# A change to a kernel

A Trainium2 kernel in raw Bass. Each change is traced through the code before it is run; then its result is given, and at the end why.

## The inputs

From the reference program:

~~~python
kernel_name = 'mk_rec_standalone_d1_rec_r8_fbc810'
_drawn_inputs = setup_inputs
def setup_inputs(seed: int=0):
    np.random.seed(seed)
    _w = jnp.asarray
    def _rec_inputs():
        import jax
        import jax.numpy as jnp
        _rk = jax.random.key(seed)
        r_target_key = -0.00154741 + 1.00114 * jax.random.normal(jax.random.fold_in(_rk, 1), (512, 64), jnp.float32)
        r_item_keys = -0.00010897 + 0.999902 * jax.random.normal(jax.random.fold_in(_rk, 2), (512, 200, 64), jnp.float32)
        r_item_values = 0.000157846 + 1.00013 * jax.random.normal(jax.random.fold_in(_rk, 3), (512, 200, 64), jnp.float32)
        r_mask = jax.random.randint(jax.random.fold_in(_rk, 4), (512, 200), 0, 2, jnp.int32)
        return (r_target_key, r_item_keys, r_item_values, r_mask)
    r_target_key, r_item_keys, r_item_values, r_mask = _rec_inputs()
    def _L0_rec_setup():
        import jax, jax.numpy as jnp
        import numpy as np
        B, L, D = (512, 200, 64)
        key = jax.random.key(seed)
        ks = jax.random.split(key, 7)
        target_key = jax.random.normal(ks[0], (B, D), dtype=jnp.float32)
        item_keys = jax.random.normal(ks[1], (B, L, D), dtype=jnp.float32)
        item_values = jax.random.normal(ks[2], (B, L, D), dtype=jnp.float32)
        mask = jax.random.randint(ks[3], (B, L), 0, 2, dtype=jnp.int32)
        scale = 1.0 / np.sqrt(D)
        W_target = jax.random.uniform(ks[4], (D, D), jnp.float32, -scale, scale)
        W_item = jax.random.uniform(ks[5], (D, D), jnp.float32, -scale, scale)
        W_value = jax.random.uniform(ks[6], (D, D), jnp.float32, -scale, scale)
        return {'target_key': target_key, 'item_keys': item_keys, 'item_values': item_values, 'mask': mask, 'W_target': W_target, 'W_item': W_item, 'W_value': W_value}
    _L0_rec_all = _L0_rec_setup()
    _L0_rec_in = {k: v for k, v in _L0_rec_all.items() if k in ('W_target', 'W_item', 'W_value')}
    del _L0_rec_all
    return {'r_target_key': r_target_key, 'r_item_keys': r_item_keys, 'r_item_values': r_item_values, 'r_mask': r_mask, 'L0_rec_W_target': _L0_rec_in['W_target'], 'L0_rec_W_item': _L0_rec_in['W_item'], 'L0_rec_W_value': _L0_rec_in['W_value']}
def setup_inputs(seed=0):
    import zlib
    import numpy as np
    out = dict(_drawn_inputs(seed))
    spreads = {}
    factors = {}
    for name, (base, spread) in spreads.items():
        noise = np.random.default_rng([zlib.crc32(name.encode()), seed]).standard_normal(out[name].shape)
        drawn = base * np.exp(spread * noise) if base else spread * noise
        out[name] = jnp.asarray(drawn.astype(out[name].dtype))
    for name, factor in factors.items():
        out[name] = (out[name] * factor).astype(out[name].dtype)
    return out
~~~

## The kernel

This version passes the check below.

~~~python
from contextlib import ExitStack
import concourse.bass as bass
from concourse import mybir
ALU = mybir.AluOpType
ACT = mybir.ActivationFunctionType
F32 = mybir.dt.float32
AX_X = mybir.AxisListType.X
P = 128
GRP = 4
GU = P // GRP
PAIRS = GU // 2
NT = 4
PAIRS_T = PAIRS // NT
FULL = 128
HALF = 64
EIGHTH = 8
HALVES = PAIRS // 2
HALVES_T = HALVES // NT
PITCH = GU + 2
PITCH_H = GU + 4
MASKED = 1.0e8
def masked_attention_kernel(nc, w_query, targets, w_value_cols, mask_rows, keys, values, out):
    B, D = out.shape
    L = mask_rows.shape[2]
    NBLK = B // P
    KB = L
    VB = 2 * D
    N_FULL = PAIRS_T * GRP
    N_HALF = HALVES_T * GRP
    KCOLS = N_FULL * KB
    VCOLS = (N_FULL + N_HALF + 1) * VB
    assert FULL + HALF + EIGHTH == L and 2 * D == P and B % P == 0
    CUT = N_FULL * VB
    out_blocks = out.rearrange("(n u) d -> n u d", u=P)
    with ExitStack() as ctx:
        def sb(name, shape, dt=F32):
            return ctx.enter_context(nc.sbuf_tensor(name, shape, dt))
        def psum(name, shape):
            return ctx.enter_context(nc.psum_tensor(name, shape, F32))
        def sem(name):
            return ctx.enter_context(nc.semaphore(name))
        key_ring = sb("key_ring", [P, NT, KCOLS])
        value_ring = sb("value_ring", [P, NT, VCOLS])
        w_query_sb = sb("w_query_sb", [D, 2, D])
        targets_sb = sb("targets_sb", [D, B])
        w_value_t = sb("w_value_t", [D, D])
        w_both = sb("w_both", [D, 2 * D])
        mask_sb = sb("mask_sb", [P, NBLK, L], mask_rows.dtype)
        mask_bias = sb("mask_bias", [P, NBLK, L])
        ident = sb("ident", [P, P])
        own_pair = sb("own_pair", [P, PAIRS, 2])
        pick = sb("pick", [P, 2, P])
        sta_query = sb("sta_query", [P, GRP, PAIRS, PITCH])
        sta_full = sb("sta_full", [P, GRP, PAIRS, PITCH])
        sta_half = sb("sta_half", [P, GRP, HALVES, PITCH_H])
        sta_eighth = sb("sta_eighth", [P, GRP, PAIRS, 2])
        biased = sb("biased", [P, L])
        neg_max = sb("neg_max", [P, 1])
        expd = sb("expd", [P, L])
        half_twice = sb("half_twice", [P, 2, HALF])
        eighth_again = sb("eighth_again", [P, PAIRS, EIGHTH])
        exp_sum = sb("exp_sum", [P, NBLK])
        inv_sum = sb("inv_sum", [P, NBLK])
        context = sb("context", [P, 2, D])
        context_t = sb("context_t", [D, P])
        result = sb("result", [P, NBLK, D])
        ps_query = psum("ps_query", [P, B])
        ps_scores = psum("ps_scores", [P, 512])
        ps_turn_full = psum("ps_turn_full", [P, 512])
        ps_turn_rest = psum("ps_turn_rest", [P, 512])
        ps_context = psum("ps_context", [P, 512])
        ps_small = psum("ps_small", [P, 512])
        ps_full_t = ps_turn_full[:, 0:P]
        ps_half_t = ps_turn_rest[:, 0:P]
        ps_eighth_t = ps_turn_rest[:, P:2 * P]
        ps_w_both = ps_small[0:D, 256:256 + 2 * D]
        ps_context_t = ps_small[0:D, 0:P]
        ps_project = ps_small[:, P:P + D]
        s_w_query = sem("s_w_query")
        s_targets = sem("s_targets")
        s_w_value = sem("s_w_value")
        s_mask = sem("s_mask")
        s_key = [sem(f"s_key{s}") for s in range(NT)]
        s_value = [sem(f"s_value{s}") for s in range(NT)]
        s_value_rest = sem("s_value_rest")
        s_key_used = sem("s_key_used")
        s_value_used = sem("s_value_used")
        s_fill = sem("s_fill")
        s_ident = sem("s_ident")
        s_pick = sem("s_pick")
        s_own = sem("s_own")
        s_query_zero = sem("s_query_zero")
        s_full_zero = sem("s_full_zero")
        s_half_zero = sem("s_half_zero")
        s_both = sem("s_both")
        s_both_copied = sem("s_both_copied")
        s_query = sem("s_query")
        s_sta_even = sem("s_sta_even")
        s_sta_odd = sem("s_sta_odd")
        s_mask_bias = sem("s_mask_bias")
        s_biased = sem("s_biased")
        s_neg_max = sem("s_neg_max")
        s_exp = sem("s_exp")
        s_half_twice = sem("s_half_twice")
        s_eighth_again = sem("s_eighth_again")
        s_inv_sum = sem("s_inv_sum")
        s_turn_full = sem("s_turn_full")
        s_turn_rest = sem("s_turn_rest")
        s_sta_full = sem("s_sta_full")
        s_sta_rest = sem("s_sta_rest")
        s_context = sem("s_context")
        s_context_t = sem("s_context_t")
        s_context_t_copied = sem("s_context_t_copied")
        s_project = sem("s_project")
        s_result = sem("s_result")
        s_stored = sem("s_stored")
        block = ctx.enter_context(nc.Block())
        @block.sync
        def _(sp):
            for n in range(NBLK):
                for s in range(NT):
                    if n > 0:
                        sp.wait_ge(s_key_used, NT * (n - 1) + s + 1)
                    sp.dma_start(key_ring[:, s, :], keys[n * NT + s]).then_inc(s_key[s], 16)
                for s in range(NT):
                    if n > 0:
                        sp.wait_ge(s_value_used, NT * (n - 1) + s + 1)
                    tile = values[n * NT + s]
                    if n == NBLK - 1 and s == NT - 1:
                        sp.dma_start(value_ring[:, s, 0:CUT], tile[:, 0:CUT]).then_inc(s_value[s], 16)
                        sp.dma_start(value_ring[:, s, CUT:], tile[:, CUT:]).then_inc(s_value_rest, 16)
                    else:
                        sp.dma_start(value_ring[:, s, :], tile).then_inc(s_value[s], 16)
        @block.gpsimd
        def _(pool):
            nc.gpsimd.memset(ident[:], 0.0).then_inc(s_fill, 1)
            pool.wait_ge(s_fill, 1)
            nc.gpsimd.affine_select(out=ident[:], in_=ident[:], compare_op=ALU.not_equal, fill=1.0, base=0,
                                    pattern=[[-1, P]], channel_multiplier=1).then_inc(s_ident, 1)
            nc.gpsimd.memset(own_pair[:], 1.0).then_inc(s_fill, 1)
            pool.wait_ge(s_fill, 2)
            nc.gpsimd.affine_select(out=own_pair[:], in_=own_pair[:], compare_op=ALU.is_ge, fill=0.0, base=0,
                                    pattern=[[-EIGHTH, PAIRS], [0, 2]], channel_multiplier=1).then_inc(s_fill, 1)
            pool.wait_ge(s_fill, 3)
            nc.gpsimd.affine_select(out=own_pair[:], in_=own_pair[:], compare_op=ALU.is_ge, fill=0.0,
                                    base=EIGHTH - 1, pattern=[[EIGHTH, PAIRS], [0, 2]],
                                    channel_multiplier=-1).then_inc(s_own, 1)
            nc.gpsimd.memset(sta_full[:], 0.0).then_inc(s_full_zero, 1)
            nc.gpsimd.memset(sta_half[:], 0.0).then_inc(s_half_zero, 1)
            nc.gpsimd.memset(pick[:], 0.0).then_inc(s_fill, 1)
            pool.wait_ge(s_fill, 4)
            for e in range(2):
                nc.gpsimd.affine_select(out=pick[:, e, e::2], in_=pick[:, e, e::2], compare_op=ALU.not_equal,
                                        fill=1.0, base=-e, pattern=[[-2, P // 2]],
                                        channel_multiplier=1).then_inc(s_pick, 1)
            for n in range(NBLK):
                pool.wait_ge(s_exp, n + 1)
                if n > 0:
                    pool.wait_ge(s_turn_rest, n)
                nc.gpsimd.tensor_copy(half_twice[:], expd[:, FULL:FULL + HALF].unsqueeze(1).to_broadcast([P, 2, HALF])) \
                    .then_inc(s_half_twice, 1)
        @block.scalar
        def _(act):
            act.dma_start(w_query_sb[:], w_query).then_inc(s_w_query, 16)
            act.dma_start(targets_sb[:], targets).then_inc(s_targets, 16)
            act.dma_start(mask_sb[:], mask_rows).then_inc(s_mask, 16)
            act.dma_start(w_value_t[:], w_value_cols).then_inc(s_w_value, 16)
            act.wait_ge(s_both, 1)
            nc.scalar.mul(w_both[:], ps_w_both, float(D) ** -0.5).then_inc(s_both_copied, 1)
            def place_odd_queries(n):
                if n == 0:
                    act.wait_ge(s_query_zero, 1)
                    act.wait_ge(s_query, 1)
                else:
                    act.wait_ge(s_query, 2)
                    act.wait_ge(s_key_used, NT * n)
                users = ps_query[D:P, n * P:(n + 1) * P].rearrange("p (g i e) -> p g i e", g=GRP, e=2)
                nc.scalar.copy(sta_query[D:P, :, :, 1], users[:, :, :, 1]).then_inc(s_sta_odd, 1)
            def exponentials(n):
                act.wait_ge(s_neg_max, n + 1)
                if n > 0:
                    act.wait_ge(s_turn_full, n)
                    act.wait_ge(s_half_twice, n)
                    act.wait_ge(s_eighth_again, n)
                nc.scalar.activation(expd[:], biased[:], ACT.Exp, bias=neg_max[:, 0:1], scale=1.0,
                                     accum_out=exp_sum[:, n:n + 1]).then_inc(s_exp, 1)
            def place_full(n):
                if n == 0:
                    act.wait_ge(s_full_zero, 1)
                act.wait_ge(s_turn_full, n + 1)
                nc.scalar.copy(sta_full[:, :, :, 0:2], ps_full_t.rearrange("p (g i e) -> p g i e", g=GRP, e=2)) \
                    .then_inc(s_sta_full, 1)
            def turn_context(n):
                act.wait_ge(s_context_t, n + 1)
                nc.scalar.copy(context_t[:], ps_context_t).then_inc(s_context_t_copied, 1)
            def finish(n):
                act.wait_ge(s_project, n + 1)
                act.wait_ge(s_inv_sum, n + 1)
                nc.scalar.activation(result[:, n, :], ps_project, ACT.Copy, scale=inv_sum[:, n:n + 1]) \
                    .then_inc(s_result, 1)
                act.wait_ge(s_result, n + 1)
                act.dma_start(out_blocks[n], result[:, n, :]).then_inc(s_stored, 16)
            place_odd_queries(0)
            for n in range(NBLK):
                if n > 0:
                    turn_context(n - 1)
                    finish(n - 1)
                exponentials(n)
                place_full(n)
                if n < NBLK - 1:
                    place_odd_queries(n + 1)
            turn_context(NBLK - 1)
            finish(NBLK - 1)
            act.wait_ge(s_stored, 16 * NBLK)
        @block.vector
        def _(dve):
            nc.vector.memset(sta_query[:], 0.0).then_inc(s_query_zero, 1)
            def place_even_queries(n):
                if n == 0:
                    dve.wait_ge(s_query_zero, 1)
                    dve.wait_ge(s_query, 1)
                else:
                    dve.wait_ge(s_query, 2)
                    dve.wait_ge(s_key_used, NT * n)
                users = ps_query[0:D, n * P:(n + 1) * P].rearrange("p (g i e) -> p g i e", g=GRP, e=2)
                nc.vector.tensor_copy(sta_query[0:D, :, :, 0], users[:, :, :, 0]).then_inc(s_sta_even, 1)
            def shift(n):
                dve.wait_ge(s_key_used, NT * (n + 1))
                if n == 0:
                    dve.wait_ge(s_mask_bias, 1)
                else:
                    dve.wait_ge(s_exp, n)
                nc.vector.tensor_tensor(biased[:], ps_scores[:, 0:L], mask_bias[:, n, :], ALU.add) \
                    .then_inc(s_biased, 1)
                dve.wait_ge(s_biased, n + 1)
                nc.vector.tensor_reduce(neg_max[:], biased[:], AX_X, ALU.max, negate=True).then_inc(s_neg_max, 1)
            def repeat_eighth(n):
                dve.wait_ge(s_exp, n + 1)
                if n > 0:
                    dve.wait_ge(s_turn_rest, n)
                nc.vector.tensor_copy(eighth_again[:],
                                      expd[:, FULL + HALF:L].unsqueeze(1).to_broadcast([P, PAIRS, EIGHTH])) \
                    .then_inc(s_eighth_again, 1)
            def place_rest(n):
                if n == 0:
                    dve.wait_ge(s_half_zero, 1)
                    dve.wait_ge(s_own, 1)
                dve.wait_ge(s_turn_rest, n + 1)
                halves = ps_half_t.rearrange("p (g h e) -> p g h e", g=GRP, e=4)
                nc.vector.tensor_copy(sta_half[0:HALF, :, :, 0:2], halves[0:HALF, :, :, 0:2]).then_inc(s_sta_rest, 1)
                nc.vector.tensor_copy(sta_half[HALF:P, :, :, 2:4], halves[HALF:P, :, :, 2:4]).then_inc(s_sta_rest, 1)
                nc.vector.tensor_tensor(
                    sta_eighth[:].rearrange("p g i e -> p g (i e)"), ps_eighth_t.rearrange("p (g m) -> p g m", g=GRP),
                    own_pair[:].rearrange("p i e -> p (i e)").unsqueeze(1).to_broadcast([P, GRP, GU]),
                    ALU.mult).then_inc(s_sta_rest, 1)
            def invert_sum(n):
                dve.wait_ge(s_exp, n + 1)
                nc.vector.reciprocal(inv_sum[:, n:n + 1], exp_sum[:, n:n + 1]).then_inc(s_inv_sum, 1)
            def take_context(n):
                dve.wait_ge(s_value_used, NT * (n + 1))
                if n > 0:
                    dve.wait_ge(s_context_t, n)
                nc.vector.tensor_copy(context[:], ps_context[:, 0:VB].rearrange("p (e d) -> p e d", e=2)) \
                    .then_inc(s_context, 1)
            place_even_queries(0)
            dve.wait_ge(s_mask, 16)
            nc.vector.tensor_scalar(mask_bias[:], mask_sb[:], -1.0, MASKED, ALU.add, ALU.mult).then_inc(s_mask_bias, 1)
            for n in range(NBLK):
                shift(n)
                repeat_eighth(n)
                place_rest(n)
                invert_sum(n)
                if n < NBLK - 1:
                    place_even_queries(n + 1)
                take_context(n)
        @block.tensor
        def _(pe):
            pe.wait_ge(s_w_query, 16)
            nc.tensor.matmul(ps_w_both, w_query_sb[:, 0, :],
                             w_query_sb[:, 1, :].unsqueeze(1).to_broadcast([D, 2, D]),
                             start=True, stop=True).then_inc(s_both, 1)
            pe.wait_ge(s_both_copied, 1)
            pe.wait_ge(s_targets, 16)
            nc.tensor.matmul(ps_query[:, 0:P], w_both[:], targets_sb[:, 0:P], start=True, stop=True) \
                .then_inc(s_query, 1)
            def window(sta, pitch, g, i):
                return sta[:, g].rearrange("p i c -> p (i c)")[:, i * GU:(i + 1) * GU]
            def score(n, s):
                pe.wait_ge(s_key[s], 16 * (n + 1))
                if s == 0:
                    pe.wait_ge(s_sta_even, n + 1)
                    pe.wait_ge(s_sta_odd, n + 1)
                    if n > 0:
                        pe.wait_ge(s_biased, n)
                for k in range(PAIRS_T):
                    for g in range(GRP):
                        c = (k * GRP + g) * KB
                        last = nc.tensor.matmul(
                            ps_scores[g * GU:(g + 1) * GU, 0:L], window(sta_query, PITCH, g, s * PAIRS_T + k),
                            key_ring[:, s, c:c + KB], start=s == 0 and k == 0,
                            stop=s == NT - 1 and k == PAIRS_T - 1)
                last.then_inc(s_key_used, 1)
            def turn_weights(n):
                if n == 0:
                    pe.wait_ge(s_ident, 1)
                pe.wait_ge(s_exp, n + 1)
                nc.tensor.transpose(ps_full_t, expd[:, 0:FULL], ident[:]).then_inc(s_turn_full, 1)
                if n > 0:
                    pe.wait_ge(s_sta_rest, 3 * n)
                pe.wait_ge(s_half_twice, n + 1)
                nc.tensor.transpose(ps_half_t, half_twice[:].rearrange("p r l -> p (r l)"), ident[:])
                pe.wait_ge(s_eighth_again, n + 1)
                nc.tensor.transpose(ps_eighth_t, eighth_again[:].rearrange("p r l -> p (r l)"), ident[:]) \
                    .then_inc(s_turn_rest, 1)
            def weigh(n, s):
                pe.wait_ge(s_value[s], 16 * (n + 1))
                if s == 0:
                    pe.wait_ge(s_sta_full, n + 1)
                    if n > 0:
                        pe.wait_ge(s_context, n)
                for k in range(PAIRS_T):
                    for g in range(GRP):
                        c = (k * GRP + g) * VB
                        nc.tensor.matmul(ps_context[g * GU:(g + 1) * GU, 0:VB],
                                         window(sta_full, PITCH, g, s * PAIRS_T + k), value_ring[:, s, c:c + VB],
                                         start=s == 0 and k == 0, stop=False)
                if s == 0:
                    pe.wait_ge(s_sta_rest, 3 * (n + 1))
                if n == NBLK - 1 and s == NT - 1:
                    pe.wait_ge(s_value_rest, 16)
                c = (N_FULL + N_HALF) * VB
                nc.tensor.matmul(ps_context[s * GU:(s + 1) * GU, 0:VB],
                                 sta_eighth[:, s].rearrange("p i e -> p (i e)"), value_ring[:, s, c:c + VB],
                                 start=False, stop=False)
                for k in range(HALVES_T):
                    for g in range(GRP):
                        c = (N_FULL + k * GRP + g) * VB
                        last = nc.tensor.matmul(
                            ps_context[g * GU:(g + 1) * GU, 0:VB], window(sta_half, PITCH_H, g, s * HALVES_T + k),
                            value_ring[:, s, c:c + VB], start=False, stop=s == NT - 1 and k == HALVES_T - 1)
                last.then_inc(s_value_used, 1)
            def pick_context(n):
                if n == 0:
                    pe.wait_ge(s_pick, 2)
                pe.wait_ge(s_context, n + 1)
                nc.tensor.matmul(ps_context_t, context[:, 0, :], pick[:, 0, :], start=True, stop=False)
                nc.tensor.matmul(ps_context_t, context[:, 1, :], pick[:, 1, :], start=False, stop=True) \
                    .then_inc(s_context_t, 1)
            def project(n):
                if n == 0:
                    pe.wait_ge(s_w_value, 16)
                else:
                    pe.wait_ge(s_result, n)
                pe.wait_ge(s_context_t_copied, n + 1)
                nc.tensor.matmul(ps_project, context_t[:], w_value_t[:], start=True, stop=True).then_inc(s_project, 1)
            for n in range(NBLK):
                for s in range(NT):
                    score(n, s)
                    if n == 0 and s == 0:
                        nc.tensor.matmul(ps_query[:, P:B], w_both[:], targets_sb[:, P:B], start=True, stop=True) \
                            .then_inc(s_query, 1)
                    if n > 0 and s == 0:
                        pick_context(n - 1)
                    if n > 0 and s == 1:
                        project(n - 1)
                turn_weights(n)
                for s in range(NT):
                    weigh(n, s)
            pick_context(NBLK - 1)
            project(NBLK - 1)
def kernel(**inputs):
    import numpy as np
    import concourse.bacc as bacc
    from concourse.bass_utils import run_bass_kernel_spmd
    target, mask = np.asarray(inputs["r_target_key"]), np.asarray(inputs["r_mask"])
    B, L = mask.shape
    D = target.shape[1]
    NBLK = B // P
    tiles = NBLK * NT
    k = np.asarray(inputs["r_item_keys"]).reshape(NBLK, GRP, NT, PAIRS_T, 2, L, D)
    k = k.transpose(0, 2, 4, 6, 3, 1, 5).reshape(tiles, P, PAIRS_T * GRP * L)
    v = np.asarray(inputs["r_item_values"]).reshape(NBLK, GRP, PAIRS, 2, L, D)
    full = v[..., 0:FULL, :].reshape(NBLK, GRP, NT, PAIRS_T, 2, FULL, D)
    full = full.transpose(0, 2, 5, 3, 1, 4, 6).reshape(tiles, P, PAIRS_T * GRP * 2 * D)
    half = v[..., FULL:FULL + HALF, :].reshape(NBLK, GRP, NT, HALVES_T, 2, 2, HALF, D)
    half = half.transpose(0, 2, 4, 6, 3, 1, 5, 7).reshape(tiles, P, HALVES_T * GRP * 2 * D)
    eighth = v[..., FULL + HALF:L, :].transpose(0, 1, 2, 4, 3, 5).reshape(tiles, P, 2 * D)
    arrays = {
        "w_query": np.stack([inputs["L0_rec_W_target"], inputs["L0_rec_W_item"]], axis=1),
        "targets": target.T,
        "w_value_cols": np.asarray(inputs["L0_rec_W_value"]).T,
        "mask_rows": mask.reshape(NBLK, P, L).transpose(1, 0, 2),
        "keys": k,
        "values": np.concatenate([full, half, eighth], axis=2),
    }
    arrays = {name: np.ascontiguousarray(a) for name, a in arrays.items()}
    nc = bacc.Bacc("TRN2", target_bir_lowering=False, num_devices=1)
    args = [nc.dram_tensor(name, a.shape, mybir.dt.from_np(a.dtype), kind="ExternalInput").ap()
            for name, a in arrays.items()]
    out = nc.dram_tensor("out", target.shape, F32, kind="ExternalOutput").ap()
    masked_attention_kernel(nc, *args, out)
    r = run_bass_kernel_spmd(nc, [arrays], core_ids=[0])
    return r.results[0]["out"]
~~~

## The check

Each version is built for the chip and then run in the instruction-level simulator with its race detector on. The run must end, and the outputs must be finite and agree with the reference within bounds. A version can fail by a data race, a semaphore race, a deadlock, NaN or inf, wrong values, a read of memory that it has not written, or a refusal by the build. The simulator fills memory that was never written with NaN and refuses most reads of bytes that still belong to an earlier tile.

## Change 1, to the kernel above

~~~diff
--- before.py
+++ after.py
@@ -30,7 +30,9 @@
     KCOLS = N_FULL * KB
     VCOLS = (N_FULL + N_HALF + 1) * VB
     assert FULL + HALF + EIGHTH == L and 2 * D == P and B % P == 0
-    CUT = N_FULL * VB
+    HALF_AT = VB
+    FULL_AT = HALF_AT + N_HALF * VB
+    CUTS = (1, 3, PAIRS_T)
     out_blocks = out.rearrange("(n u) d -> n u d", u=P)
     with ExitStack() as ctx:
         def sb(name, shape, dt=F32):
@@ -43,13 +45,13 @@
         value_ring = sb("value_ring", [P, NT, VCOLS])
         w_query_sb = sb("w_query_sb", [D, 2, D])
         targets_sb = sb("targets_sb", [D, B])
-        w_value_t = sb("w_value_t", [D, D])
+        w_value_twice = sb("w_value_twice", [P, D])
         w_both = sb("w_both", [D, 2 * D])
         mask_sb = sb("mask_sb", [P, NBLK, L], mask_rows.dtype)
         mask_bias = sb("mask_bias", [P, NBLK, L])
         ident = sb("ident", [P, P])
         own_pair = sb("own_pair", [P, PAIRS, 2])
-        pick = sb("pick", [P, 2, P])
+        own_parity = sb("own_parity", [P, PAIRS * GRP, 2])
         sta_query = sb("sta_query", [P, GRP, PAIRS, PITCH])
         sta_full = sb("sta_full", [P, GRP, PAIRS, PITCH])
         sta_half = sb("sta_half", [P, GRP, HALVES, PITCH_H])
@@ -61,8 +63,8 @@
         eighth_again = sb("eighth_again", [P, PAIRS, EIGHTH])
         exp_sum = sb("exp_sum", [P, NBLK])
         inv_sum = sb("inv_sum", [P, NBLK])
-        context = sb("context", [P, 2, D])
-        context_t = sb("context_t", [D, P])
+        context = sb("context", [P, 2 * D])
+        context_t = sb("context_t", [P, P])
         result = sb("result", [P, NBLK, D])
         ps_query = psum("ps_query", [P, B])
         ps_scores = psum("ps_scores", [P, 512])
@@ -74,7 +76,7 @@
         ps_half_t = ps_turn_rest[:, 0:P]
         ps_eighth_t = ps_turn_rest[:, P:2 * P]
         ps_w_both = ps_small[0:D, 256:256 + 2 * D]
-        ps_context_t = ps_small[0:D, 0:P]
+        ps_context_t = ps_small[:, 0:P]
         ps_project = ps_small[:, P:P + D]
         s_w_query = sem("s_w_query")
         s_targets = sem("s_targets")
@@ -82,12 +84,12 @@
         s_mask = sem("s_mask")
         s_key = [sem(f"s_key{s}") for s in range(NT)]
         s_value = [sem(f"s_value{s}") for s in range(NT)]
-        s_value_rest = sem("s_value_rest")
+        s_value_piece = [sem(f"s_value_piece{c}") for c in range(len(CUTS))]
         s_key_used = sem("s_key_used")
         s_value_used = sem("s_value_used")
         s_fill = sem("s_fill")
         s_ident = sem("s_ident")
-        s_pick = sem("s_pick")
+        s_parity = sem("s_parity")
         s_own = sem("s_own")
         s_query_zero = sem("s_query_zero")
         s_full_zero = sem("s_full_zero")
@@ -127,8 +129,12 @@
                         sp.wait_ge(s_value_used, NT * (n - 1) + s + 1)
                     tile = values[n * NT + s]
                     if n == NBLK - 1 and s == NT - 1:
-                        sp.dma_start(value_ring[:, s, 0:CUT], tile[:, 0:CUT]).then_inc(s_value[s], 16)
-                        sp.dma_start(value_ring[:, s, CUT:], tile[:, CUT:]).then_inc(s_value_rest, 16)
+                        begin = 0
+                        for c, cut in enumerate(CUTS):
+                            end = FULL_AT + cut * GRP * VB
+                            sp.dma_start(value_ring[:, s, begin:end], tile[:, begin:end]) \
+                                .then_inc(s_value_piece[c], 16)
+                            begin = end
                     else:
                         sp.dma_start(value_ring[:, s, :], tile).then_inc(s_value[s], 16)
         @block.gpsimd
@@ -147,12 +153,6 @@
                                     channel_multiplier=-1).then_inc(s_own, 1)
             nc.gpsimd.memset(sta_full[:], 0.0).then_inc(s_full_zero, 1)
             nc.gpsimd.memset(sta_half[:], 0.0).then_inc(s_half_zero, 1)
-            nc.gpsimd.memset(pick[:], 0.0).then_inc(s_fill, 1)
-            pool.wait_ge(s_fill, 4)
-            for e in range(2):
-                nc.gpsimd.affine_select(out=pick[:, e, e::2], in_=pick[:, e, e::2], compare_op=ALU.not_equal,
-                                        fill=1.0, base=-e, pattern=[[-2, P // 2]],
-                                        channel_multiplier=1).then_inc(s_pick, 1)
             for n in range(NBLK):
                 pool.wait_ge(s_exp, n + 1)
                 if n > 0:
@@ -164,7 +164,7 @@
             act.dma_start(w_query_sb[:], w_query).then_inc(s_w_query, 16)
             act.dma_start(targets_sb[:], targets).then_inc(s_targets, 16)
             act.dma_start(mask_sb[:], mask_rows).then_inc(s_mask, 16)
-            act.dma_start(w_value_t[:], w_value_cols).then_inc(s_w_value, 16)
+            act.dma_start(w_value_twice[:], w_value_cols).then_inc(s_w_value, 16)
             act.wait_ge(s_both, 1)
             nc.scalar.mul(w_both[:], ps_w_both, float(D) ** -0.5).then_inc(s_both_copied, 1)
             def place_odd_queries(n):
@@ -190,9 +190,6 @@
                 act.wait_ge(s_turn_full, n + 1)
                 nc.scalar.copy(sta_full[:, :, :, 0:2], ps_full_t.rearrange("p (g i e) -> p g i e", g=GRP, e=2)) \
                     .then_inc(s_sta_full, 1)
-            def turn_context(n):
-                act.wait_ge(s_context_t, n + 1)
-                nc.scalar.copy(context_t[:], ps_context_t).then_inc(s_context_t_copied, 1)
             def finish(n):
                 act.wait_ge(s_project, n + 1)
                 act.wait_ge(s_inv_sum, n + 1)
@@ -203,18 +200,19 @@
             place_odd_queries(0)
             for n in range(NBLK):
                 if n > 0:
-                    turn_context(n - 1)
                     finish(n - 1)
                 exponentials(n)
                 place_full(n)
                 if n < NBLK - 1:
                     place_odd_queries(n + 1)
-            turn_context(NBLK - 1)
             finish(NBLK - 1)
             act.wait_ge(s_stored, 16 * NBLK)
         @block.vector
         def _(dve):
             nc.vector.memset(sta_query[:], 0.0).then_inc(s_query_zero, 1)
+            for e in range(2):
+                nc.vector.memset(own_parity[e * D:(e + 1) * D, :, e], 1.0).then_inc(s_parity, 1)
+                nc.vector.memset(own_parity[e * D:(e + 1) * D, :, 1 - e], 0.0).then_inc(s_parity, 1)
             def place_even_queries(n):
                 if n == 0:
                     dve.wait_ge(s_query_zero, 1)
@@ -260,12 +258,21 @@
                 dve.wait_ge(s_value_used, NT * (n + 1))
                 if n > 0:
                     dve.wait_ge(s_context_t, n)
-                nc.vector.tensor_copy(context[:], ps_context[:, 0:VB].rearrange("p (e d) -> p e d", e=2)) \
-                    .then_inc(s_context, 1)
+                nc.vector.tensor_copy(context[:], ps_context[:, 0:VB]).then_inc(s_context, 1)
+            def keep_own(n):
+                if n == 0:
+                    dve.wait_ge(s_parity, 4)
+                else:
+                    dve.wait_ge(s_project, n)
+                dve.wait_ge(s_context_t, n + 1)
+                nc.vector.tensor_tensor(context_t[:], ps_context_t, own_parity[:].rearrange("p i e -> p (i e)"),
+                                        ALU.mult).then_inc(s_context_t_copied, 1)
             place_even_queries(0)
             dve.wait_ge(s_mask, 16)
             nc.vector.tensor_scalar(mask_bias[:], mask_sb[:], -1.0, MASKED, ALU.add, ALU.mult).then_inc(s_mask_bias, 1)
             for n in range(NBLK):
+                if n > 0:
+                    keep_own(n - 1)
                 shift(n)
                 repeat_eighth(n)
                 place_rest(n)
@@ -273,6 +280,7 @@
                 if n < NBLK - 1:
                     place_even_queries(n + 1)
                 take_context(n)
+            keep_own(NBLK - 1)
         @block.tensor
         def _(pe):
             pe.wait_ge(s_w_query, 16)
@@ -312,47 +320,56 @@
                 pe.wait_ge(s_eighth_again, n + 1)
                 nc.tensor.transpose(ps_eighth_t, eighth_again[:].rearrange("p r l -> p (r l)"), ident[:]) \
                     .then_inc(s_turn_rest, 1)
+            def weigh_full(n, s, k):
+                for g in range(GRP):
+                    c = FULL_AT + (k * GRP + g) * VB
+                    last = nc.tensor.matmul(
+                        ps_context[g * GU:(g + 1) * GU, 0:VB], window(sta_full, PITCH, g, s * PAIRS_T + k),
+                        value_ring[:, s, c:c + VB], start=s == 0 and k == 0,
+                        stop=s == NT - 1 and k == PAIRS_T - 1)
+                return last
+            def weigh_rest(n, s):
+                nc.tensor.matmul(ps_context[s * GU:(s + 1) * GU, 0:VB],
+                                 sta_eighth[:, s].rearrange("p i e -> p (i e)"), value_ring[:, s, 0:VB],
+                                 start=False, stop=False)
+                for k in range(HALVES_T):
+                    for g in range(GRP):
+                        c = HALF_AT + (k * GRP + g) * VB
+                        last = nc.tensor.matmul(
+                            ps_context[g * GU:(g + 1) * GU, 0:VB], window(sta_half, PITCH_H, g, s * HALVES_T + k),
+                            value_ring[:, s, c:c + VB], start=False, stop=False)
+                return last
             def weigh(n, s):
-                pe.wait_ge(s_value[s], 16 * (n + 1))
+                in_pieces = n == NBLK - 1 and s == NT - 1
+                if not in_pieces:
+                    pe.wait_ge(s_value[s], 16 * (n + 1))
                 if s == 0:
                     pe.wait_ge(s_sta_full, n + 1)
                     if n > 0:
                         pe.wait_ge(s_context, n)
-                for k in range(PAIRS_T):
-                    for g in range(GRP):
-                        c = (k * GRP + g) * VB
-                        nc.tensor.matmul(ps_context[g * GU:(g + 1) * GU, 0:VB],
-                                         window(sta_full, PITCH, g, s * PAIRS_T + k), value_ring[:, s, c:c + VB],
-                                         start=s == 0 and k == 0, stop=False)
-                if s == 0:
+                    for k in range(PAIRS_T):
+                        weigh_full(n, s, k)
                     pe.wait_ge(s_sta_rest, 3 * (n + 1))
-                if n == NBLK - 1 and s == NT - 1:
-                    pe.wait_ge(s_value_rest, 16)
-                c = (N_FULL + N_HALF) * VB
-                nc.tensor.matmul(ps_context[s * GU:(s + 1) * GU, 0:VB],
-                                 sta_eighth[:, s].rearrange("p i e -> p (i e)"), value_ring[:, s, c:c + VB],
-                                 start=False, stop=False)
-                for k in range(HALVES_T):
-                    for g in range(GRP):
-                        c = (N_FULL + k * GRP + g) * VB
-                        last = nc.tensor.matmul(
-                            ps_context[g * GU:(g + 1) * GU, 0:VB], window(sta_half, PITCH_H, g, s * HALVES_T + k),
-                            value_ring[:, s, c:c + VB], start=False, stop=s == NT - 1 and k == HALVES_T - 1)
+                    last = weigh_rest(n, s)
+                else:
+                    if in_pieces:
+                        pe.wait_ge(s_value_piece[0], 16)
+                    weigh_rest(n, s)
+                    for k in range(PAIRS_T):
+                        if in_pieces and k in CUTS:
+                            pe.wait_ge(s_value_piece[CUTS.index(k) + 1], 16)
+                        last = weigh_full(n, s, k)
                 last.then_inc(s_value_used, 1)
-            def pick_context(n):
-                if n == 0:
-                    pe.wait_ge(s_pick, 2)
+            def turn_context(n):
                 pe.wait_ge(s_context, n + 1)
-                nc.tensor.matmul(ps_context_t, context[:, 0, :], pick[:, 0, :], start=True, stop=False)
-                nc.tensor.matmul(ps_context_t, context[:, 1, :], pick[:, 1, :], start=False, stop=True) \
-                    .then_inc(s_context_t, 1)
+                nc.tensor.transpose(ps_context_t, context[:], ident[:]).then_inc(s_context_t, 1)
             def project(n):
                 if n == 0:
                     pe.wait_ge(s_w_value, 16)
                 else:
                     pe.wait_ge(s_result, n)
                 pe.wait_ge(s_context_t_copied, n + 1)
-                nc.tensor.matmul(ps_project, context_t[:], w_value_t[:], start=True, stop=True).then_inc(s_project, 1)
+                nc.tensor.matmul(ps_project, context_t[:], w_value_twice[:], start=True, stop=True).then_inc(s_project, 1)
             for n in range(NBLK):
                 for s in range(NT):
                     score(n, s)
@@ -360,13 +377,13 @@
                         nc.tensor.matmul(ps_query[:, P:B], w_both[:], targets_sb[:, P:B], start=True, stop=True) \
                             .then_inc(s_query, 1)
                     if n > 0 and s == 0:
-                        pick_context(n - 1)
+                        turn_context(n - 1)
                     if n > 0 and s == 1:
                         project(n - 1)
                 turn_weights(n)
                 for s in range(NT):
                     weigh(n, s)
-            pick_context(NBLK - 1)
+            turn_context(NBLK - 1)
             project(NBLK - 1)
 def kernel(**inputs):
     import numpy as np
@@ -388,10 +405,10 @@
     arrays = {
         "w_query": np.stack([inputs["L0_rec_W_target"], inputs["L0_rec_W_item"]], axis=1),
         "targets": target.T,
-        "w_value_cols": np.asarray(inputs["L0_rec_W_value"]).T,
+        "w_value_cols": np.concatenate([np.asarray(inputs["L0_rec_W_value"]).T] * 2, axis=0),
         "mask_rows": mask.reshape(NBLK, P, L).transpose(1, 0, 2),
         "keys": k,
-        "values": np.concatenate([full, half, eighth], axis=2),
+        "values": np.concatenate([eighth, half, full], axis=2),
     }
     arrays = {name: np.ascontiguousarray(a) for name, a in arrays.items()}
     nc = bacc.Bacc("TRN2", target_bir_lowering=False, num_devices=1)
~~~

### Trace

1. The diff, hunk by hunk.
 - Constants: `CUT` goes; `HALF_AT`, `FULL_AT` and `CUTS = (1, 3, PAIRS_T)` come.
 - SBUF: `w_value_twice` [128,64], `own_parity` [128,64,2], `context` [128,128], `context_t` [128,128]; `pick` goes.
 - PSUM: `ps_context_t` becomes all 128 partitions of `ps_small[:, 0:P]`.
 - Semaphores: `s_value_piece[0..2]` replace `s_value_rest`; `s_parity` replaces `s_pick`.
 - sync: the last value tile comes in three DMAs.
 - gpsimd: the `pick` fills and one `s_fill` wait go.
 - scalar: `turn_context` goes; the weight DMA is renamed.
 - vector: four memsets, a flat `take_context`, and a new `keep_own`.
 - tensor: `weigh` is reordered, and a transpose replaces the two pick matmuls.
 - host: weights stacked twice, values packed as eighth, half, full.

2. Value layout. PAIRS=16, PAIRS_T=4, N_FULL=16, HALVES_T=2, N_HALF=8, VB=128, VCOLS=25*128=3200. HALF_AT=128 and FULL_AT=128+1024=1152. The host's `np.concatenate([eighth, half, full], axis=2)` gives widths 128, 1024, 2048, so the parts start at 0, 128, 1152. `weigh_rest` reads 0:VB and then `HALF_AT + (k * GRP + g) * VB`, ending at 1152. `weigh_full` ends at 1152+15*128+128=3200. All agree. Eighth tile index is n*4+g, and `sta_eighth[:, s]` writes quadrant s, so tile s meets group s.

3. Pieces of tile n=3, s=3. Ends are 1152+512=1664, 1152+1536=2688 and 1152+2048=3200. Does each `weigh_full` read only landed columns? k=0 reads 1152:1664, inside piece 0, awaited by `pe.wait_ge(s_value_piece[0], 16)`. k=1 is in CUTS at index 0, so piece 1 is awaited; k=1 and k=2 read 1664:2688, exactly piece 1. k=3 has index 1, so piece 2 is awaited, and 2688:3200 is piece 2. Each semaphore carries one DMA, and the Trainium skill's page on DMA says only the full 16 means all data landed; each wait asks for 16. `s_value[3]` ends at 48, and its last wait is 16*3 at n=2. Closed.

4. Overwrite of the ring slot. Before the pieces, SP executes `sp.wait_ge(s_value_used, NT * (n - 1) + s + 1)` = 12. The twelfth increment rides on the last matmul of weigh(2,3), now `weigh_full` k=3, g=3. The Trainium skill (TensorE page) has matmuls complete in program order, so the earlier reads are finished too. `last` is bound in both branches.

5. Accumulation flags. Could a rest matmul run before the bank is cleared? For s=0 the full matmuls run first: k=0 has `start=s == 0 and k == 0` true for g=0..3, one per 32-partition quadrant; the rest follows with start=False. For s=1..3 the rest comes first with start=False and adds to quadrants whose columns 0:128 already have their bits set. The PSUM page clears bits by bank × quadrant, so the four starts at k=0 do not disturb each other. The stop sits on s=3, k=3 for every g, the final matmul in each quadrant. Every product is still added once.

6. Sta operands. At s=0, `s_sta_full` is awaited before full and `s_sta_rest` 3*(n+1) before rest. For s≥1 the rest comes first, but PE has already passed that wait at s=0. `place_rest` issues three increments per block and its values are 3, 6, 9, 12. The `s_context` wait for n>0 still precedes the first write of `ps_context`.

7. `own_parity`. PAIRS*GRP=64 pairs, two columns, 128 columns. For e=0: partitions 0:64 get column parity 0 =1, parity 1 =0. For e=1: partitions 64:128 get parity 1 =1, parity 0 =0. All bytes are written, at start partitions 0 and 64. `keep_own(0)` waits `s_parity` 4, the complete total of one queue's increments. The multiply has one PSUM input and one SBUF input, legal under the single-PSUM-input rule, and writes fp32 SBUF.

8. Arithmetic. `context` row u holds column e*64+d for both parities; the right half is e=u%2. The transpose gives partition e*64+d, column u. The mask keeps u%2==e. Projection contracts 128 partitions against W.T stacked twice, which is the sum over d of the kept half times W.T. Is the discarded half finite, since 0*NaN would spread? It is softmax weights times the partner user's values, or zero-filled stationary columns; all finite. Output [128,64] fits columns 128:192. The fp32 transpose uses `ident`, awaited in `turn_weights(0)` before any `turn_context`.

9. Order around `context` and `context_t`. `take_context(n)` waits `s_context_t` n, so transpose n-1 is done reading `context`. `keep_own(n)` waits `s_project` n, so projection n-1 is done with `context_t`. `turn_context(n)` overwrites `ps_context_t` after PE's own wait `s_context_t_copied` n in `project(n-1)`. `project(n)` waits `s_result` n before overwriting `ps_project`.

10. Bank collisions in `ps_small`. ScalarE reads `ps_project` in finish(n-1); can PE's turn_context(n) overlap it? PE first passes weigh(n,0), which waits `s_sta_full` n+1; that comes from place_full(n), behind `act.wait_ge(s_result, n)` on ScalarE. Closed. VectorE's `keep_own(n)` read and PE's `project(n)` write are separated by `s_context_t_copied`; ScalarE's finish follows that projection. The early `ps_w_both` read ends before `s_both_copied`, which PE awaits. No pair overlaps.

11. Deadlock, first trip n=1. VectorE stops in keep_own(0) on `s_context_t` 1. PE needs score(1,0): `s_sta_even` 2 came from place_even_queries(1) before take_context(0); `s_sta_odd` 2 came from ScalarE at the end of its block 0; `s_biased` 1 is done. Then turn_context(0) needs `s_context` 1, done. PE continues, project(0) follows keep_own(0), finish(0) follows, and exponentials(1) follows shift(1). Middle trip n=2: keep_own(1) waits `s_project` 1, set in block 1. `project(1)` waits `s_result` 1, set by finish(0). End: take_context(3), turn_context(3), keep_own(3) with `s_project` 3, project(3) with `s_result` 3, then finish(3). No cycle.

12. Removed waits. ScalarE lost its `s_context_t` wait, but finish(n-1) waits `s_project` n, which is later on PE. Place_full(n) still waits `s_turn_full` n+1, behind weigh(n-1). Pool lost `s_fill` 4; the others reach 3, and `ident` and `own_pair` wait on 1, 2, 3 as before. No use of `s_pick`, `s_value_rest` or `pick` remains. SBUF shrinks by 512 bytes per partition (`pick` 1024, `own_parity` 512).

13. Weighing. No fault was met. The riskiest new access is VectorE's rewrite of `context_t` in `keep_own`, closed by `dve.wait_ge(s_project, n)`; next is the piecewise read of the last tile, closed by the `CUTS.index(k) + 1` wait. The forecast is that the version passes.

Verdict before the run: it passes the check (chance of passing: 94 in 100).

### Result

The version passed the check. It also gave the right result on a Trainium2 chip.

## Why change 1 passed

A near version failed with a data race:

~~~text
RaceCondition: Serialization hazard (Pool instruction with Q7 core 4 writing SBUF partitions 64-79 then Pool instruction with Q7 core 0 writing SBUF partitions 64-79): the earlier instruction is Pool instruction #12 and engine Pool is only synchronized with Pool instructions through #9 when the current instruction issues; two Q7 cores both reading, or both writing, the same 16 SBUF partitions at the same time can corrupt data and hang the Pool engine (seen on trn2 hardware). Make the Pool engine wait for the earlier instruction's completion before it issues the current one.
Earlier instruction:
[cut]
~~~

From that version to this one:

~~~diff
--- before.py
+++ after.py
@@ -154,7 +154,4 @@
             nc.gpsimd.memset(sta_full[:], 0.0).then_inc(s_full_zero, 1)
             nc.gpsimd.memset(sta_half[:], 0.0).then_inc(s_half_zero, 1)
-            for e in range(2):
-                nc.gpsimd.memset(own_parity[e * D:(e + 1) * D, :, e], 1.0).then_inc(s_parity, 1)
-                nc.gpsimd.memset(own_parity[e * D:(e + 1) * D, :, 1 - e], 0.0).then_inc(s_parity, 1)
             for n in range(NBLK):
                 pool.wait_ge(s_exp, n + 1)
@@ -214,4 +211,7 @@
         def _(dve):
             nc.vector.memset(sta_query[:], 0.0).then_inc(s_query_zero, 1)
+            for e in range(2):
+                nc.vector.memset(own_parity[e * D:(e + 1) * D, :, e], 1.0).then_inc(s_parity, 1)
+                nc.vector.memset(own_parity[e * D:(e + 1) * D, :, 1 - e], 0.0).then_inc(s_parity, 1)
             def place_even_queries(n):
                 if n == 0:
~~~

The easiest place to break was the engine that fills `own_parity`. In this version VectorE runs `nc.vector.memset(own_parity[e * D:(e + 1) * D, :, e], 1.0)` and its partner. `keep_own(0)` runs on the same engine, behind `dve.wait_ge(s_parity, 4)`.

The near version issued the same four memsets on Pool, straight after the memsets of `sta_full` and `sta_half`, with no wait between. Q7 cores are counted from the start partition of the operand. In a 128-partition memset core 4 writes partitions 64-79; in the e=1 memset, which starts at partition 64, core 0 writes them. The message reports exactly that order, core 4 then core 0. It does not print the pair; the earlier one is likely the `sta_half` memset, the later one the first e=1 memset. The tensors differ, so the hazard lies in the partitions and cores, not in shared bytes.

The rule comes from the message: Pool must wait for the earlier instruction before it issues the later one. Every Pool compute instruction left here starts at partition 0 and spans 128 partitions, so each core keeps its own 16. The unwaited `sta_full` and `sta_half` memsets are protected by that.

The trace in hindsight. The forecast was right. Step 7 came nearest: it checked the fills of all 128 columns, the start partitions 0 and 64, and the wait for `s_parity` 4. It did not ask what the start at 64 would mean on Pool, and step 12 looked only at Pool's `s_fill` counts, so the property that the near version shows was left unchecked. Step 13 named the `context_t` rewrite as riskiest; its closing wait is real, but no run shown tests its removal. Steps 2 to 5 recount correctly: offsets 0, 128, 1152, piece ends 1664, 2688, 3200, and `s_value_used` 12. The pass, and the right result on the chip, settle the value layout, the parity mask and the order of waits for this version.

To carry over. When a fill of a partition range that starts above 0 is placed on an engine, check whether that engine is Pool: its Q7 cores count from the operand's start partition, so where the fill and another Pool instruction with another start have different Q7 cores both writing, or both reading, the same 16 partitions, a completion wait or an explicit drain is needed between them, even on different tensors.
